# A change to a kernel

A Trainium2 kernel in Tile. Each change is traced through the code before it is run; then its result is given, and at the end why.

## The inputs

From the reference program:

~~~python
kernel_name = 'mk_macaron_d4_jaxref_r8_7e680e'
~~~

The reference program's inputs, by name, type and shape:

~~~text
L0_attn_x: float32 [4, 1024, 128]
L0_attn_Wq: float32 [128, 128]
L0_attn_Wk: float32 [128, 128]
L0_attn_Wv: float32 [128, 128]
L0_attn_Wfc: float32 [128, 128]
L0_ffn_router_w: float32 [8, 128]
L0_ffn_w1: float32 [8, 512, 128]
L0_ffn_b1: float32 [8, 512]
L0_ffn_w2: float32 [8, 128, 512]
L0_ffn_b2: float32 [8, 128]
L1_attn_w_qkv: float32 [128, 384]
L1_attn_w_out: float32 [128, 128]
L1_attn_b_out: float32 [128]
L1_ffn_w_gate: int32 [384, 128]
L1_ffn_w_up: int32 [384, 128]
L1_ffn_w_down: int32 [128, 384]
L2_attn_Wq: float32 [128, 128]
L2_attn_bq: float32 [128]
L2_attn_Wk: float32 [128, 128]
L2_attn_bk: float32 [128]
L2_attn_Wv: float32 [128, 128]
L2_attn_bv: float32 [128]
L2_attn_gamma: float32 []
L2_ffn_router_w: float32 [128, 8]
L2_ffn_router_b: float32 [8]
L2_ffn_w1: float32 [8, 128, 512]
L2_ffn_b1: float32 [8, 512]
L2_ffn_w2: float32 [8, 512, 128]
L2_ffn_b2: float32 [8, 128]
L3_attn_time_maa_x: float32 [128]
L3_attn_time_maa_w: float32 [128]
L3_attn_time_maa_k: float32 [128]
L3_attn_time_maa_v: float32 [128]
L3_attn_time_maa_r: float32 [128]
L3_attn_time_maa_g: float32 [128]
L3_attn_time_maa_w1: float32 [128, 160]
L3_attn_time_maa_w2: float32 [5, 32, 128]
L3_attn_time_decay: float32 [128]
L3_attn_time_decay_w1: float32 [128, 64]
L3_attn_time_decay_w2: float32 [64, 128]
L3_attn_time_faaaa: float32 [16, 8]
L3_attn_W_r: float32 [128, 128]
L3_attn_W_k: float32 [128, 128]
L3_attn_W_v: float32 [128, 128]
L3_attn_W_g: float32 [128, 128]
L3_attn_W_o: float32 [128, 128]
L3_attn_ln_gamma: float32 [128]
L3_attn_ln_beta: float32 [128]
L3_ffn_W_r: float32 [128, 128]
L3_ffn_W_k: float32 [128, 128]
L3_ffn_W_v: float32 [128, 128]
L3_ffn_mu_r: float32 [128]
L3_ffn_mu_k: float32 [128]
~~~

## The kernel

This version passes the check below. Parts that the changes do not touch are left out, as marked.

~~~python
import math
from contextlib import ExitStack
import numpy as np
import concourse.bass as bass
import concourse.tile as tile
from concourse import mybir
from concourse._compat import with_exitstack
F32 = mybir.dt.float32
I32 = mybir.dt.int32
AF = mybir.ActivationFunctionType
ALU = mybir.AluOpType
AX = mybir.AxisListType
P = 128
B, S, D = 4, 1024, 128
NH, HD = 16, 8
NE, FC = 8, 4
NT = S // P
HALF = 512
GROUP = 2
GT = GROUP * NT
SLOTS = P
BLOCKS = (GT * P * 2 + NE * (SLOTS - 1)) // SLOTS
MOE_W = 2 * FC * P + FC + D
HIDC = 3
LN_EPS = 1e-5
GN_EPS = 1e-5 * 64
L2_EPS = 1e-6
STAGES = ("l0", "l1_attn", "l2", "l3")
def _pack(items):
    cols = []
    for _, a in items:
        a = np.asarray(a)
        a = a.reshape(a.shape[0], -1)
        if a.shape[0] < P:
            a = np.concatenate([a, np.zeros((P - a.shape[0], a.shape[1]), a.dtype)], 0)
        cols.append(a)
    return np.ascontiguousarray(np.concatenate(cols, 1))
def _where(items):
    at, out = 0, {}
    for name, a in items:
        shape = np.shape(a)
        n = int(np.prod(shape[1:]))
        out[name] = (at, n, shape)
        at += n
    return out
# ... lines 46 to 50 left out
    c0 = [
        ("ident", np.eye(P, dtype=f)),
        ("mean", np.full((P, P), 1.0 / P, f)),
        ("rev", np.broadcast_to((8 - n8).astype(f), (P, 8))),
        ("below", (p[:, None] < p[None, :]).astype(f)),
        ("ones", np.ones((P, P), f)),
# ... lines 57 to 76 left out
    c3 = [
        ("sums", (h[:, None, None] == np.arange(32) - NH * turned).astype(f)),
        ("vrows", ((p % 32)[:, None, None] == NH * turned + h).astype(f)),
        ("bonus", (h[:, None] == p % NH).astype(f)),
        ("gcenter", np.eye(P, dtype=f) - (p[:, None] % NH == p % NH).astype(f) / HD),
        ("gmean", (p[:, None] % NH == n16).astype(f) / HD),
    ]
    return {"c0": c0, "c1": c1, "c2": c2, "c3": c3}
def _col(v):
    return np.asarray(v).reshape(-1, 1)
def _moe_pack(w1, w2, b1, b2):
    w2 = w2.reshape(FC, P, NE, D).transpose(1, 2, 0, 3).reshape(P, NE, FC * D)
    b1 = b1.reshape(NE, FC, P).transpose(2, 0, 1)
    return np.concatenate([w1, w2, b1, np.broadcast_to(b2, (P, NE, D))], 2)
def _packs(i):
    bc = np.broadcast_to
# ... lines 93 to 98 left out
    wv = i["L0_attn_Wv"].T.reshape(D, NH, HD).transpose(0, 2, 1).reshape(D, D)
# ... lines 100 to 143 left out
    at = np.arange(P)
# ... lines 145 to 167 left out
class Macaron:
    def __init__(self, ctx, tc, x, out, packs, where):
        self.tc, self.nc = tc, tc.nc
        self.x, self.out, self.packs, self.where = x, out, packs, where
        pool = lambda name, bufs, **k: ctx.enter_context(tc.tile_pool(name=name, bufs=bufs, **k))
        self.res = pool("res", 1)
        self.wpool = pool("weights", 1)
        self.n = 0
    def name(self, s):
        self.n += 1
        return f"{s}_{self.n}"
    def t(self, pool, shape, tag, dtype=F32, **k):
        return pool.tile(shape, dtype, tag=tag, name=self.name(tag), **k)
    def psum(self, name, bufs):
        return self.tc.tile_pool(name=self.name(name), bufs=bufs, space=bass.MemoryType.PSUM, reuse_waits="tile")
    def mm(self, out, lhsT, rhs, start=True, stop=True):
        self.nc.tensor.matmul(out, lhsT, rhs, start=start, stop=stop)
    def load(self, name, pool=None, tag=None, pieces=1):
        src = self.packs[name]
        n = src.shape[1]
        sb = self.t(pool or self.wpool, [P, n], tag or name, dtype=src.dtype)
# ... lines 189 to 193 left out
        for part, (at, size, shape) in self.where[name].items():
# ... lines 195 to 199 left out
    def add_half(self, b, c, o):
        X = self.X[b]
        self.nc.vector.scalar_tensor_tensor(X[:, c], o, 0.5, X[:, c], ALU.mult, ALU.add)
    def centered(self, w, n):
        p = self.t(self.side, [P, HALF], "bank")[:, 0:n]
        self.mm(p, self.c0["center"], w)
        out = self.t(self.res, [P, n], "cw", bufs=4)
        self.nc.scalar.copy(out, p)
        return out
    def scales(self, pool, wp, sq, tag):
        var = self.t(pool, [P, NT], "bank")
        for i in range(NT):
            self.mm(var[:, i : i + 1], sq[:, i * P : (i + 1) * P], self.c0["mean"][:, 0:1])
        std = self.t(wp, [P, NT], tag + "std")
        self.nc.scalar.activation(std, var, AF.Sqrt, bias=self.eps_ln)
        r = self.t(wp, [P, NT], tag + "rstd")
        self.nc.vector.reciprocal(r, std)
        return r
    def route(self, ps, wp, m, batches, out):
        nc, c0 = self.nc, self.c0
        v = nc.vector
        mark = "abcd"[batches[0]]
        one = lambda shape, tag, dtype=F32: self.t(wp, shape, tag + mark, dtype, bufs=1)
        bank = lambda shape: self.t(ps, list(shape), "bank")
        rows = self.tc.dram_tile([GT * P, D], F32, name=self.name("rows"))
        L = one([P, GT, NE], "g_l")
        for n, b in enumerate(batches):
            X = self.X[b]
# ... lines 228 to 252 left out
        wide = lambda a: a.to_broadcast(full)
        rev = wide(c0["rev"].unsqueeze(1))
        pick = one([P, 2, GT, NE], "g_pick")
        at = one(full, "g_at")
        def top(L, n):
            top = small(f"g_m{n}")
            v.tensor_reduce(top, L, AX.X, ALU.max)
            v.tensor_tensor(at, L, wide(top), ALU.is_equal)
            v.tensor_tensor(at, at, rev, ALU.mult)
            first = small(f"g_f{n}")
            v.tensor_reduce(first, at, AX.X, ALU.max)
            v.tensor_tensor(pick[:, n], at, wide(first), ALU.is_equal)
            return top
# ... lines 266 to 276 left out
        tiles = counts[:, 1, :]
        upto = one([P, NE, GT], "g_upto")
        v.tensor_tensor_scan(upto.rearrange("p e i -> p (e i)"), c0["ones"], tiles, 0.0, ALU.mult, ALU.add)
        of = one([P, NE, 1], "g_of")
        v.tensor_reduce(of, tiles.rearrange("p (e i) -> p e i", i=GT), AX.X, ALU.add)
        sq = [P, NE, GT]
# ... lines 283 to 286 left out
        ends = one([P, NE, 1], "g_ends")
# ... lines 288 to 295 left out
        mine = one(all_, "g_mine")
        v.tensor_tensor(mine, pick, upto.rearrange("p e i -> p i e").unsqueeze(1).to_broadcast(all_), ALU.mult)
        slot = one([P, 2 * GT, 1], "g_slot", I32)
# ... lines 299 to 303 left out
        lane, col = one([P, 2 * GT, 1], "g_lane"), one([P, 2 * GT, 1], "g_col")
# ... lines 305 to 308 left out
        past = one(sh, "g_past")
# ... lines 310 to 322 left out
        held = bank((P, BLOCKS))
# ... lines 324 to 327 left out
            v.tensor_tensor(lanes, c0["lane"].unsqueeze(1).to_broadcast(sh), lane[:, c].to_broadcast(sh), ALU.is_equal)
# ... lines 329 to 348 left out
        out.update(rows=rows, source=source, target=target, expert=expert, p1=p1, p2=p2)
        yield 2
    def experts(self, ps, wp, weights, func, plan):
        nc = self.nc
        SP = mybir.EngineType.SP
        rows, source, target, expert = (plan[k] for k in ("rows", "source", "target", "expert"))
        res = plan["res"] = self.tc.dram_tile([2 * GT * P + BLOCKS * P, D], F32, name=self.name("res"))
        group = self.name("scatter")
        at = lambda ap: bass.IndirectOffsetOnAxis(ap=ap, axis=0)
        bank = lambda shape: self.t(ps, list(shape), "bank")
        def down(k, w, h):
            o = bank((P, D))
            for fc in range(FC):
                self.mm(o, h[:, fc, :], w[:, (FC + fc) * P : (FC + fc + 1) * P], start=fc == 0, stop=fc == FC - 1)
            y = self.t(wp, [P, D], "e_y", bufs=6)
            nc.vector.tensor_tensor(y, o, w[:, MOE_W - D :], ALU.add)
            ins = nc.gpsimd.indirect_dma_start(
                out=res[:, :], out_offset=at(target[:, k : k + 1]), in_=y, in_offset=None
            )
            self.tc.declare_no_dep(ins.ins, group=group, reason="the slots of a group have rows of their own")
            self.tc.add_to_no_dep_group(group, ins.ins)
# ... lines 370 to 382 left out
            nc.tensor.transpose(tp, xg, self.c0["ident"])
# ... lines 384 to 395 left out
        yield 1
    def combine(self, ps, wp, batches, plan):
        nc = self.nc
        for n, b in enumerate(batches):
# ... lines 400 to 412 left out
                    nc.tensor.transpose(tp[:, j, :], y[1][:, i, :], self.c0["ident"])
                self.add_half(b, slice(h * HALF, (h + 1) * HALF), tp.rearrange("p i t -> p (i t)"))
            yield 6
    def l0_attn(self, ps, wp, m, b):
        nc = self.nc
        v = nc.vector
        X = self.X[b]
        scale = 1.0 / math.sqrt(HD)
        bank = lambda shape=(P, HALF): self.t(ps, list(shape), "bank")
        sq = self.t(wp, [P, S], "sq", bufs=1)
# ... lines 423 to 429 left out
        def projected(i):
            pq = bank((P, 3 * D))
            self.mm(pq, X[:, i * P : (i + 1) * P], m["wqkvc"])
            qkv = self.t(wp, [P, 3, D], "qkv", bufs=3)
            nc.scalar.mul(qkv.rearrange("p a b -> p (a b)"), pq, r[:, i : i + 1])
            return qkv
# ... lines 436 to 449 left out
        def summed(qkv, ex):
            sm = self.t(wp, [P, NH, 1], "sm")
            v.tensor_reduce(sm, ex, AX.X, ALU.add)
            v.reciprocal(sm, sm)
            values = qkv[:, 2, :].rearrange("p (d t) -> p d t", d=HD)
            sh = [P, NH, HD, NH]
            pv = self.t(wp, sh, "prod", bufs=3)
            v.tensor_tensor(pv, ex.unsqueeze(2).to_broadcast(sh), values.unsqueeze(1).to_broadcast(sh), ALU.mult)
            o = self.t(wp, [P, NH, HD], "o")
            v.tensor_reduce(o, pv, AX.X, ALU.add)
            v.tensor_tensor(o, o, sm.to_broadcast([P, NH, HD]), ALU.mult)
            return o.rearrange("p h d -> p (h d)")
# ... lines 462 to 474 left out
            nc.tensor.transpose(oT, o, self.c0["ident"])
# ... lines 476 to 482 left out
    def l1_weights(self):
        nc = self.nc
        with self.tc.tile_pool(name="l1int", bufs=1) as ip:
            raw = self.load("l1f", ip)
            out = {}
            for k, r in raw.items():
                out[k] = self.t(self.wpool, [P, HIDC, P], f"l1f_{k}")
                flat = r if len(r.shape) == 2 else r.rearrange("p a b -> p (a b)")
                nc.vector.tensor_scalar(
                    out[k].rearrange("p a b -> p (a b)"), flat, float(np.float32(1.0 / 127.0)), None, ALU.mult
                )
        return out
    def l1_ffn(self, ps, wp, m, b):
        nc, c0 = self.nc, self.c0
        X = self.X[b]
        bank = lambda shape=(P, HALF): self.t(ps, list(shape), "bank")
        halves = [slice(h * HALF, (h + 1) * HALF) for h in range(2)]
        sq, xc = self.t(wp, [P, S], "sq", bufs=1), self.t(wp, [P, S], "xc", bufs=1)
# ... lines 501 to 529 left out
    def l1_attn(self, m, c1):
        nc = self.nc
        scale = HD ** -0.5
        LEAD, RING = 11, 4
        v = nc.vector
        PE = mybir.EngineType.PE
        with ExitStack() as ctx:
            enter = ctx.enter_context
            wp = enter(self.tc.tile_pool(name="l1a", bufs=2))
# ... lines 539 to 554 left out
            ons, dense = {}, {}
            def project(w, x):
                o = two()
                for h in range(2):
                    self.mm(o[:, h * HALF : (h + 1) * HALF], w, x[:, h * HALF : (h + 1) * HALF])
                return o
            def prepare(b):
                c, X = self.c0, self.X[b]
                cen = project(c["center"], X)
# ... lines 564 to 599 left out
            def spread(n):
                b, g4 = n // 4, n % 4
                for tag, to in (("qd", qz), ("kd", kz)):
                    for g in range(4):
                        at, of = 32 * g + 1, (4 * g4 + g) * HD
                        nc.sync.dma_start(out=to[n % RING][at : at + HD, :], in_=dense[b, tag][of : of + HD, :])
                nc.gpsimd.tensor_copy(
                    va[n % RING][:, :, :, 1 : 1 + HD],
                    dense[b, "vd"][:, :, 32 * g4 : 32 * g4 + 32].rearrange("p t (h d) -> p t h d", d=HD),
                )
            def greatest(unit, pair, nm):
                n, (c, it, h) = unit // 16, (unit // 8, unit % 8 // 2, unit % 2)
                at = (c % 2 * 4 + it) * P
                s = two((P, 2, HALF))
                for j in range(2):
                    rows = slice(64 * pair + 32 * j, 64 * pair + 32 * j + 32)
                    self.mm(s[:, j, :], qz[n % RING][rows, at : at + P], kz[n % RING][rows, h * HALF : (h + 1) * HALF])
                v.tensor_reduce(nm[:, it, h, 2 * pair : 2 * pair + 2], s, AX.X, ALU.max, negate=True)
            def shifted(chunk, nm, qm):
                top = tops[chunk % 2]
                v.tensor_tensor(top[:, :, :, 0], nm[:, :, 0, :], nm[:, :, 1, :], ALU.min)
                yield
                tp = two((P, HALF))
                for i in range(4):
                    nc.tensor.transpose(
                        tp[:, i * P : (i + 1) * P], top[:, i].rearrange("p g r -> p (g r)"), self.c0["ident"]
                    )
                at = chunk % 2 * HALF
                v.tensor_tensor(qm, qz[chunk // 2 % RING][:, at : at + HALF], tp, ALU.add)
                yield
            def scores(unit, pair, qm, es):
                n, jt = unit // 16, unit % 8
                for j in range(2):
                    g = 2 * pair + j
                    rows = slice(32 * g, 32 * g + 32)
                    s = self.t(p2, [P, HALF], "s")
                    self.mm(s, kz[n % RING][rows, jt * P : (jt + 1) * P], qm[rows, :])
                    es[g] = self.t(wp, [P, HALF], "e", bufs=10)
                    nc.scalar.activation(es[g], s, AF.Exp, scale=scale)
            def values(unit, o, es, half):
                n, jt = unit // 16, unit % 8
                c = slice(half * HALF // 2, (half + 1) * HALF // 2)
                for g in range(4):
                    self.mm(
                        o[32 * g : 32 * g + 32, c], va[n % RING][:, jt, g, :], es[g][:, c],
                        start=jt == 0 and half == 0, stop=jt == NT - 1 and half == 1,
                    )
            def normalized(chunk, o):
# ... lines 648 to 667 left out
                if g4 == 3:
# ... lines 669 to 681 left out
                    X = self.X[b]
# ... lines 683 to 720 left out
    def l2_decay(self, ps, wp, m, c2):
        nc = self.nc
        v = nc.vector
        one = lambda shape, tag: self.t(wp, shape, tag, bufs=1)
        gp = one([P, 8], "gp")
# ... lines 726 to 728 left out
        G = one([P, P], "G")
# ... lines 730 to 739 left out
    def l2_attn(self, ps, wp, m, decay, b):
        nc, c0 = self.nc, self.c0
        v = nc.vector
        X = self.X[b]
        gp, G, grow = decay
        bank = lambda shape=(P, HALF): self.t(ps, list(shape), "bank")
        halves = [slice(h * HALF, (h + 1) * HALF) for h in range(2)]
        sq, xc = self.t(wp, [P, S], "sq", bufs=1), self.t(wp, [P, S], "xc", bufs=1)
# ... lines 748 to 754 left out
        xn, q, k = (self.t(wp, [P, S], tag, bufs=1) for tag in ("xn", "q", "k"))
# ... lines 756 to 773 left out
        for i in range(NT):
            c = slice(i * P, (i + 1) * P)
            kvp = bank((P, 2 * D))
            self.mm(kvp, xn[:, c], m["wkv"])
            kv = self.t(wp, [P, 3 * D], "kv", bufs=3)
            v.tensor_tensor(kv[:, 0 : 2 * D], m["bkv"], kvp, ALU.add)
            nc.vector.memset(kv[:, 2 * D :], 1.0)
            ks = self.t(wp, [P, D], "ks", bufs=3)
            v.tensor_scalar(ks, kv[:, 0:D], 0.0, G[:, P - 1 : P], ALU.max, ALU.mult)
            ap = bank((P, P))
            self.mm(ap, k[:, c], q[:, i, :])
# ... lines 785 to 787 left out
            for j in range(2):
                self.mm(nd[:, j, :], kv[:, (1 + j) * D : (2 + j) * D], at, stop=state is None)
                if state is not None:
                    self.mm(nd[:, j, :], state[:, j * D : (j + 1) * D], qs[:, i, :], start=False)
            if i < NT - 1:
                sp = bank((P, 2 * D))
                self.mm(sp, ks, kv[:, D:])
                new = self.t(wp, [P, 2 * D], "state", bufs=3)
                if state is None:
                    v.tensor_copy(new, sp)
                else:
                    v.scalar_tensor_tensor(new, state, gp[:, 7:8], sp, ALU.mult, ALU.add)
                state = new
            den = self.t(wp, [P, P], "den", bufs=3)
            v.tensor_scalar(den, nd[:, 1, :], L2_EPS, None, ALU.add)
            v.reciprocal(den, den)
            y = self.t(wp, [P, P], "y")
            v.tensor_tensor(y, den, nd[:, 0, :], ALU.mult)
            v.tensor_tensor(X[:, c], X[:, c], y, ALU.add)
            yield 5
    def normed(self, ps, wp, b, h, before):
        nc, c0 = self.nc, self.c0
        x = self.X[b][:, h * HALF : (h + 1) * HALF]
        cen = self.t(ps, [P, HALF], "bank")
        self.mm(cen, c0["center"], x)
        sq, xc = self.t(wp, [P, HALF], "n_sq", bufs=1), self.t(wp, [P, HALF], "n_xc", bufs=1)
        nc.scalar.activation(sq, cen, AF.Square)
        nc.scalar.copy(xc, cen)
        var = self.t(ps, [P, 4], "bank")
        for i in range(4):
            self.mm(var[:, i : i + 1], sq[:, i * P : (i + 1) * P], c0["mean"][:, 0:1])
        std, r = self.t(wp, [P, 4], "n_std"), self.t(wp, [P, 4], "n_r")
        nc.scalar.activation(std, var, AF.Sqrt, bias=self.eps_ln)
        nc.vector.reciprocal(r, std)
        bc = self.t(ps, [P, 4, P], "bank")
        for i in range(4):
            self.mm(bc[:, i, :], r[:, i : i + 1].to_broadcast([P, P]), c0["ident"])
        xn = self.t(wp, [P, HALF + 1], "xn")
        if before is None:
            nc.gpsimd.memset(xn[:, 0:1], 0.0)
        else:
            nc.gpsimd.tensor_copy(xn[:, 0:1], before[:, HALF:])
        nc.vector.tensor_tensor(xn[:, 1:], xc, bc.rearrange("p i t -> p (i t)"), ALU.mult)
        return xn
    def l3_ffn_weights(self, m):
        v, t = self.nc.vector, lambda n, tag: self.t(self.res, [P, n], tag)
        out = {}
        for k in "rk":
            rest = t(1, f"rest_{k}")
            v.tensor_scalar(rest, m["mu" + k], -1.0, 1.0, ALU.mult, ALU.add)
            for part, by in (("now", m["mu" + k]), ("past", rest)):
                out[part + k] = t(P, f"{part}_{k}")
                v.tensor_scalar(out[part + k], m["w" + k], by, None, ALU.mult)
        out["wv"] = t(P, "half_wv")
        v.tensor_scalar(out["wv"], m["wv"], 0.5, None, ALU.mult)
        return out
    def l3_ffn(self, ps, wp, m, b):
        nc = self.nc
        bank = lambda: self.t(ps, [P, HALF], "bank")
        xn = None
        for h in range(2):
            X = self.X[b][:, h * HALF : (h + 1) * HALF]
            xn = self.normed(ps, wp, b, h, xn)
            yield 3
            x, xp = xn[:, 1:], xn[:, 0:HALF]
            def mixed(k):
                o = bank()
                self.mm(o, m["now" + k], x, stop=False)
                self.mm(o, m["past" + k], xp, start=False)
                return o
            r, k, y = (self.t(wp, [P, HALF], tag, bufs=1) for tag in ("r", "k", "y"))
            k2 = self.t(wp, [P, HALF], "kv")
            nc.scalar.activation(k, mixed("k"), AF.Relu)
            nc.scalar.activation(k2, k, AF.Square)
            nc.scalar.activation(r, mixed("r"), AF.Sigmoid)
            yield 4
            o = bank()
            self.mm(o, m["wv"], k2)
            nc.vector.tensor_tensor(y, r, o, ALU.mult)
            nc.gpsimd.tensor_tensor(X, X, y, ALU.add)
            yield 2
    def l3_time_weights(self, m):
        v, t = self.nc.vector, lambda tag: self.t(self.res, [P, P], tag)
        out = dict(m)
        for k in ("lng", "lnb"):
            out["o" + k] = t("wo_" + k)
            v.tensor_scalar(out["o" + k], m["wo"], m[k], None, ALU.mult)
        return out
    def l3_time(self, ps, wave, wp, m, c3, b):
        nc = self.nc
        v, act, pool = nc.vector, nc.scalar.activation, nc.gpsimd
        bank = lambda shape=(P, HALF): self.t(ps, list(shape), "bank")
        four = lambda: [self.t(wave, [P, HALF], "wave") for _ in range(4)]
        one = lambda tag, rows=P, bufs=1: self.t(wp, [rows, HALF], tag, bufs=bufs)
        xn = carry = None
        for h in range(2):
            X = self.X[b][:, h * HALF : (h + 1) * HALF]
            xn = self.normed(ps, wp, b, h, xn)
            yield 3
            x, xp = xn[:, 1:], xn[:, 0:HALF]
            xx, xxx = one("xx"), one("xxx")
            pool.tensor_tensor(xx, xp, x, ALU.subtract)
            v.scalar_tensor_tensor(xxx, xx, m["maa"][:, 0:1], x, ALU.mult, ALU.add)
            lo, hi = one("lo"), one("hi", 32)
            lp = bank()
            self.mm(lp, m["w1"][:, 0:P], xxx)
            act(lo, lp, AF.Tanh)
            hp = bank((32, HALF))
            self.mm(hp, m["w1"][:, P : P + 32], xxx)
            act(hi, hp, AF.Tanh)
            yield 4
            mp = four()
            for f in range(4):
                rows = slice(32 * f, 32 * f + 32)
                self.mm(mp[f], m["w2"][rows, :], lo[rows, :])
            def mixed(f, mp):
                t = one("mix", bufs=3)
                v.scalar_tensor_tensor(t, mp, m["maa"][:, f + 1 : f + 2], xx, ALU.add, ALU.mult)
                pool.tensor_tensor(t, t, x, ALU.add)
                return t
            def project(w, x_in, rows=P):
                o = bank((rows, HALF))
                self.mm(o, w, x_in)
                return o
            dt, wdec, k, r, g, vals = one("dt", 64), one("wdec"), one("k"), one("r"), one("g"), one("vals")
            act(dt, project(m["dw1"], mixed(0, mp[0]), 64), AF.Tanh)
            nc.scalar.copy(k, project(m["wk"], mixed(1, mp[1])))
            yield 3
            act(wdec, project(m["dw2"], dt), AF.Exp, bias=m["td"])
            act(wdec, wdec, AF.Exp, scale=-1.0)
            nc.scalar.copy(vals, project(m["wv"], mixed(2, mp[2])))
            nc.scalar.copy(r, project(m["wr"], mixed(3, mp[3])))
            yield 3
            gp = bank()
            self.mm(gp, m["w2l"], hi)
            act(g, project(m["wg"], mixed(4, gp)), AF.Silu)
            ruk, y = one("ruk"), one("y")
            v.scalar_tensor_tensor(ruk, r, m["u"], k, ALU.mult, ALU.mult)
            v.tensor_tensor(y, vals, project(c3["bonus"], ruk), ALU.mult)
            yield 3
            acc = bank()
            last, carry = carry, self.t(wp, [P, HD], "carry")
            for w in range(2):
                vb = four()
                for q in range(4):
                    rows = slice(32 * q, 32 * q + 32)
                    self.mm(vb[q], c3["vrows"][rows, w, :], vals[rows, :])
                zs = []
                for q in range(4):
                    j = 4 * w + q
                    kv = one("kv", bufs=2)
                    v.tensor_tensor(kv, k, vb[q], ALU.mult)
                    st = self.t(wp, [P, HALF + 1], "st", bufs=3)
                    if last is None:
                        pool.memset(st[:, 0:1], 0.0)
                    else:
                        pool.tensor_copy(st[:, 0:1], last[:, j : j + 1])
                    v.tensor_tensor_scan(
                        st[:, 1:], wdec, kv, 0.0 if last is None else last[:, j : j + 1], ALU.mult, ALU.add
                    )
                    if h == 0:
                        pool.tensor_copy(carry[:, j : j + 1], st[:, HALF:])
                    z = one("z", bufs=6)
                    pool.tensor_tensor(z, st[:, 0:HALF], r, ALU.mult)
                    zs.append(z)
                    yield 2
                for q in range(4):
                    self.mm(acc[32 * q : 32 * q + 32, :], c3["sums"][:, w, :], zs[q], start=w == 0, stop=w == 1)
            v.tensor_tensor(y, y, acc, ALU.add)
            cen = project(c3["gcenter"], y)
            yc, sq = one("yc"), one("sq")
            act(sq, cen, AF.Square)
            nc.scalar.copy(yc, cen)
            var = bank((P, 4, NH))
            for i in range(4):
                self.mm(var[:, i, :], sq[:, i * P : (i + 1) * P], c3["gmean"])
            std, rs = self.t(wp, [P, 4, NH], "gstd"), self.t(wp, [P, 4, NH], "grs")
            act(std, var, AF.Sqrt, bias=self.eps_gn)
            v.reciprocal(rs, std)
            wide = self.t(wp, [P, 4, HD, NH], "gwide", bufs=1)
            nc.scalar.copy(wide, rs.unsqueeze(2).to_broadcast([P, 4, HD, NH]))
            yield 3
            bc = bank((P, 4, P))
            for i in range(4):
                self.mm(bc[:, i, :], wide[:, i].rearrange("p j h -> p (j h)"), self.c0["ident"])
            v.tensor_tensor(yc, yc, bc.rearrange("p i t -> p (i t)"), ALU.mult)
            pool.tensor_tensor(yc, yc, g, ALU.mult)
            o = bank()
            self.mm(o, m["olnb"], g, stop=False)
            self.mm(o, m["olng"], yc, start=False)
            v.tensor_tensor(X, X, o, ALU.add)
            yield 3
    def lanes(self, *lanes):
        lanes = [list(lane) for lane in lanes]
        clock, active, done = [0.0] * len(lanes), [None] * len(lanes), set()
        while any(lanes) or any(active):
            ready = []
            for n, lane in enumerate(lanes):
                if active[n] is None and lane and done.issuperset(lane[0][1]):
                    name, _, start = lane.pop(0)
                    active[n] = (name, start())
                    clock[n] = max(clock[n], min([clock[o] for o in range(len(lanes)) if o != n and active[o]] or [0]))
                if active[n]:
                    ready.append((clock[n], n))
            _, n = min(ready)
            cost = next(active[n][1], None)
            if cost is None:
                done.add(active[n][0])
                active[n] = None
            else:
                clock[n] += cost
    def macaron(self, name, moe, func, first, middle, last):
        weights, (side, main), wp = self.packs[name + "m"], (self.side, self.main), self.fp
        halves = [range(g, g + GROUP) for g in range(0, B, GROUP)]
        A, Z = halves
        plans = {}
        def task(kind, ps, n, half):
            plan = plans.setdefault((n, half), {})
            start = {
                "route": lambda: self.route(ps, wp, moe, half, plan),
                "experts": lambda: self.experts(ps, wp, weights, func, plan),
                "combine": lambda: self.combine(ps, wp, half, plan),
            }[kind]
            return lambda: (yield from start())
        key = lambda kind, n, half: f"{kind}{n}{half[0]}"
        t = lambda kind, ps, n, half, *after: (key(kind, n, half), after, task(kind, ps, n, half))
        by = lambda what, half: [f"{what}{b}" for b in half]
        front = [[(f"first{b}", (), lambda b=b: first(b)) for b in half] if first else [] for half in halves]
        before = [by("first", half) if first else [] for half in halves]
# ... lines 1017 to 1032 left out
    def run(self, stages):
        nc = self.nc
        self.X = []
        self.c0 = self.load("c0")
        for b in range(B):
            X = self.t(self.res, [P, S], f"x{b}")
# ... lines 1039 to 1042 left out
        self.eps_gn = self.t(self.res, [P, 1], "eps_gn")
# ... lines 1044 to 1050 left out
        def weights(name):
            if name not in have:
                have[name] = self.l1_weights() if name == "l1f" else self.load(name, tag=tags.get(name))
            return have[name]
        sb = lambda name, bufs=2, **k: self.tc.tile_pool(name=name, bufs=bufs, reuse_waits="tile", **k)
        for n, name in enumerate(stages):
# ... lines 1057 to 1059 left out
            if name in ("l0", "l2"):
                with self.psum("main", 4) as self.main, self.psum("side", 4) as self.side, sb(name + "moe") as self.fp:
                    moe = dict(weights(name + "s"))
                    moe["rwc"] = self.centered(moe["rw"], NE)
                    with ExitStack() as right:
                        enter = lambda name, bufs=2: right.enter_context(sb(name, bufs, side="right"))
                        l1f = lambda p: lambda b: self.l1_ffn(self.side, p, weights("l1f"), b)
                        m = dict(weights(name + "a"))
                        if name == "l0":
                            m["wqkvc"] = self.centered(m["wqkv"], 3 * D)
                            pa, pf = enter("l0a"), enter("l1f0")
                            attn = lambda b: self.l0_attn(self.side, pa, m, b)
                            self.macaron("l0", moe, AF.Gelu, None, attn, l1f(pf))
                        else:
                            pa, pf = enter("l2a"), enter("l1f1")
                            decay = self.l2_decay(self.side, pa, m, weights("c2"))
                            attn = lambda b: self.l2_attn(self.side, pa, m, decay, b)
                            self.macaron("l2", moe, AF.Relu, l1f(pf), attn, None)
            elif name == "l1_attn":
                with sb("ln1") as self.lnp:
                    self.l1_attn(weights("l1a"), weights("c1"))
            else:
                f, t, c3 = self.l3_ffn_weights(weights("l3f")), self.l3_time_weights(weights("l3a")), weights("c3")
                with ExitStack() as ctx:
                    wave = ctx.enter_context(self.psum("wave", 4))
                    def lane(name, side, batches):
                        ps, wp = ctx.enter_context(self.psum(name, 2)), ctx.enter_context(sb(name, side=side))
                        for b in batches:
                            yield f"ffn{b}0", (), lambda b=b: self.l3_ffn(ps, wp, f, b)
                            yield f"time{b}", (), lambda b=b: self.l3_time(ps, wave, wp, t, c3, b)
                            yield f"ffn{b}1", (), lambda b=b: self.l3_ffn(ps, wp, f, b)
                    self.lanes(lane("even", "left", range(0, B, 2)), lane("odd", "right", range(1, B, 2)))
        for b in range(B):
            nc.sync.dma_start(out=self.out[:, b * S : (b + 1) * S], in_=self.X[b])
@with_exitstack
def macaron_kernel(ctx: ExitStack, tc: tile.TileContext, x, out, packs, where, stages=STAGES):
    Macaron(ctx, tc, x, out, packs, where).run(stages)
def _build(inputs, stages=STAGES):
    import concourse.bacc as _bacc
    inputs = {k: np.asarray(v) for k, v in inputs.items()}
    nc = _bacc.Bacc("TRN2", target_bir_lowering=False, num_devices=1)
    arrays, packs, where = {}, {}, {}
    def given(name, a):
        arrays[name] = a
        return nc.dram_tensor(name, a.shape, mybir.dt.from_np(a.dtype), kind="ExternalInput").ap()
    x = given("in_x_dram", np.ascontiguousarray(inputs["L0_attn_x"].reshape(B * S, D).T))
    for name, items in _packs(inputs).items():
        packs[name] = given(f"in_{name}_dram", _pack(items))
        where[name] = _where(items)
    out = nc.dram_tensor("out_0_dram", (D, B * S), F32, kind="ExternalOutput").ap()
    with tile.TileContext(nc) as tc:
        macaron_kernel(tc, x, out, packs, where, stages)
    return nc, arrays
def kernel(**inputs):
    from concourse.bass_utils import run_bass_kernel_spmd as _run
    nc, arrays = _build(inputs)
    r = _run(nc, [arrays], core_ids=[0])
    got = r.results[0]["out_0_dram"]
    return np.ascontiguousarray(got.T).reshape(B, S, D)
~~~

## The check

Each version is built for the chip and then run in the instruction-level simulator with its race detector on. The run must end, and the outputs must be finite and agree with the reference within bounds. A version can fail by a data race, a semaphore race, a deadlock, NaN or inf, wrong values, a read of memory that it has not written, or a refusal by the build. The simulator fills memory that was never written with NaN and refuses most reads of bytes that still belong to an earlier tile. Tile gives a tile its slot at its first write; tiles of one tag take their slots in the order in which the code first writes them, while other ready work may be reordered; a deadlock over slots is found when the kernel is built.

## Change 1, to the kernel above

~~~diff
--- before.py
+++ after.py
@@ -805,18 +805,18 @@
             v.tensor_tensor(y, den, nd[:, 0, :], ALU.mult)
             v.tensor_tensor(X[:, c], X[:, c], y, ALU.add)
             yield 5
-    def normed(self, ps, wp, b, h, before):
+    def normed(self, ps, tmp, wp, b, h, before):
         nc, c0 = self.nc, self.c0
         x = self.X[b][:, h * HALF : (h + 1) * HALF]
         cen = self.t(ps, [P, HALF], "bank")
         self.mm(cen, c0["center"], x)
-        sq, xc = self.t(wp, [P, HALF], "n_sq", bufs=1), self.t(wp, [P, HALF], "n_xc", bufs=1)
+        sq, xc = self.t(tmp, [P, HALF], "n_sq"), self.t(tmp, [P, HALF], "n_xc")
         nc.scalar.activation(sq, cen, AF.Square)
         nc.scalar.copy(xc, cen)
         var = self.t(ps, [P, 4], "bank")
         for i in range(4):
             self.mm(var[:, i : i + 1], sq[:, i * P : (i + 1) * P], c0["mean"][:, 0:1])
-        std, r = self.t(wp, [P, 4], "n_std"), self.t(wp, [P, 4], "n_r")
+        std, r = self.t(tmp, [P, 4], "n_std"), self.t(tmp, [P, 4], "n_r")
         nc.scalar.activation(std, var, AF.Sqrt, bias=self.eps_ln)
         nc.vector.reciprocal(r, std)
         bc = self.t(ps, [P, 4, P], "bank")
@@ -824,48 +824,45 @@
             self.mm(bc[:, i, :], r[:, i : i + 1].to_broadcast([P, P]), c0["ident"])
         xn = self.t(wp, [P, HALF + 1], "xn")
         if before is None:
-            nc.gpsimd.memset(xn[:, 0:1], 0.0)
+            nc.vector.memset(xn[:, 0:1], 0.0)
         else:
-            nc.gpsimd.tensor_copy(xn[:, 0:1], before[:, HALF:])
+            nc.scalar.copy(xn[:, 0:1], before[:, HALF:])
         nc.vector.tensor_tensor(xn[:, 1:], xc, bc.rearrange("p i t -> p (i t)"), ALU.mult)
         return xn
     def l3_ffn_weights(self, m):
         v, t = self.nc.vector, lambda n, tag: self.t(self.res, [P, n], tag)
-        out = {}
+        out = dict(m)
         for k in "rk":
-            rest = t(1, f"rest_{k}")
-            v.tensor_scalar(rest, m["mu" + k], -1.0, 1.0, ALU.mult, ALU.add)
-            for part, by in (("now", m["mu" + k]), ("past", rest)):
-                out[part + k] = t(P, f"{part}_{k}")
-                v.tensor_scalar(out[part + k], m["w" + k], by, None, ALU.mult)
+            out["rest" + k] = t(1, f"rest_{k}")
+            v.tensor_scalar(out["rest" + k], m["mu" + k], -1.0, 1.0, ALU.mult, ALU.add)
         out["wv"] = t(P, "half_wv")
         v.tensor_scalar(out["wv"], m["wv"], 0.5, None, ALU.mult)
         return out
-    def l3_ffn(self, ps, wp, m, b):
+    def l3_ffn(self, ps, tmp, wp, m, b, h, seen):
         nc = self.nc
         bank = lambda: self.t(ps, [P, HALF], "bank")
-        xn = None
-        for h in range(2):
-            X = self.X[b][:, h * HALF : (h + 1) * HALF]
-            xn = self.normed(ps, wp, b, h, xn)
-            yield 3
-            x, xp = xn[:, 1:], xn[:, 0:HALF]
-            def mixed(k):
-                o = bank()
-                self.mm(o, m["now" + k], x, stop=False)
-                self.mm(o, m["past" + k], xp, start=False)
-                return o
-            r, k, y = (self.t(wp, [P, HALF], tag, bufs=1) for tag in ("r", "k", "y"))
-            k2 = self.t(wp, [P, HALF], "kv")
-            nc.scalar.activation(k, mixed("k"), AF.Relu)
-            nc.scalar.activation(k2, k, AF.Square)
-            nc.scalar.activation(r, mixed("r"), AF.Sigmoid)
-            yield 4
+        one = lambda tag: self.t(wp, [P, HALF], tag, bufs=1)
+        X = self.X[b][:, h * HALF : (h + 1) * HALF]
+        xn = seen[h] = self.normed(ps, tmp, wp, b, h, seen[h - 1] if h else None)
+        yield 5
+        x, xp = xn[:, 1:], xn[:, 0:HALF]
+        def mixed(k):
+            t = self.t(wp, [P, HALF], "mix")
+            nc.scalar.mul(t, xp, m["rest" + k])
+            nc.vector.scalar_tensor_tensor(t, x, m["mu" + k], t, ALU.mult, ALU.add)
             o = bank()
-            self.mm(o, m["wv"], k2)
-            nc.vector.tensor_tensor(y, r, o, ALU.mult)
-            nc.gpsimd.tensor_tensor(X, X, y, ALU.add)
-            yield 2
+            self.mm(o, m["w" + k], t)
+            return o
+        k, k2, r, y = one("t1"), one("t2"), one("t3"), one("t4")
+        nc.scalar.activation(k, mixed("k"), AF.Relu)
+        nc.scalar.activation(k2, k, AF.Square)
+        nc.scalar.activation(r, mixed("r"), AF.Sigmoid)
+        yield 4
+        o = bank()
+        self.mm(o, m["wv"], k2)
+        nc.vector.tensor_tensor(y, r, o, ALU.mult)
+        nc.gpsimd.tensor_tensor(X, X, y, ALU.add)
+        yield 3
     def l3_time_weights(self, m):
         v, t = self.nc.vector, lambda tag: self.t(self.res, [P, P], tag)
         out = dict(m)
@@ -873,110 +870,170 @@
             out["o" + k] = t("wo_" + k)
             v.tensor_scalar(out["o" + k], m["wo"], m[k], None, ALU.mult)
         return out
-    def l3_time(self, ps, wave, wp, m, c3, b):
+    def together(self, matmuls):
+        first = None
+        for out, lhsT, rhs, start, stop in reversed(matmuls):
+            i = self.nc.tensor.matmul(out, lhsT, rhs, start=start, stop=stop)
+            if first is None:
+                first = i.ins
+            else:
+                self.tc.add_manual_dep(
+                    i.ins, first.name, mybir.DependencyInfo(mybir.DependencyClass.NoSync, mybir.DependencyReason.DATA),
+                    reason="side by side",
+                )
+    def l3_prepare(self, ps, tmp, wp, m, c3, b, h, seen, out):
         nc = self.nc
         v, act, pool = nc.vector, nc.scalar.activation, nc.gpsimd
         bank = lambda shape=(P, HALF): self.t(ps, list(shape), "bank")
-        four = lambda: [self.t(wave, [P, HALF], "wave") for _ in range(4)]
         one = lambda tag, rows=P, bufs=1: self.t(wp, [rows, HALF], tag, bufs=bufs)
-        xn = carry = None
-        for h in range(2):
-            X = self.X[b][:, h * HALF : (h + 1) * HALF]
-            xn = self.normed(ps, wp, b, h, xn)
-            yield 3
-            x, xp = xn[:, 1:], xn[:, 0:HALF]
-            xx, xxx = one("xx"), one("xxx")
-            pool.tensor_tensor(xx, xp, x, ALU.subtract)
-            v.scalar_tensor_tensor(xxx, xx, m["maa"][:, 0:1], x, ALU.mult, ALU.add)
-            lo, hi = one("lo"), one("hi", 32)
-            lp = bank()
-            self.mm(lp, m["w1"][:, 0:P], xxx)
-            act(lo, lp, AF.Tanh)
-            hp = bank((32, HALF))
-            self.mm(hp, m["w1"][:, P : P + 32], xxx)
-            act(hi, hp, AF.Tanh)
-            yield 4
-            mp = four()
-            for f in range(4):
-                rows = slice(32 * f, 32 * f + 32)
-                self.mm(mp[f], m["w2"][rows, :], lo[rows, :])
-            def mixed(f, mp):
-                t = one("mix", bufs=3)
-                v.scalar_tensor_tensor(t, mp, m["maa"][:, f + 1 : f + 2], xx, ALU.add, ALU.mult)
+        xn = seen[h] = self.normed(ps, tmp, wp, b, h, seen[h - 1] if h else None)
+        yield 5
+        x, xp = xn[:, 1:], xn[:, 0:HALF]
+        xx, xxx = one("xx"), one("t1")
+        pool.tensor_tensor(xx, xp, x, ALU.subtract)
+        v.scalar_tensor_tensor(xxx, xx, m["maa"][:, 0:1], x, ALU.mult, ALU.add)
+        lo, hi = one("t2"), one("t3", 32)
+        lp = bank()
+        self.mm(lp, m["w1"][:, 0:P], xxx)
+        act(lo, lp, AF.Tanh)
+        hp = bank((32, HALF))
+        self.mm(hp, m["w1"][:, P : P + 32], xxx)
+        act(hi, hp, AF.Tanh)
+        yield 5
+        def mixed(fs):
+            mp = [bank() for _ in fs]
+            rows = [slice(32 * f, 32 * f + 32) for f in fs]
+            if fs == (4,):
+                self.mm(mp[0], m["w2l"], hi)
+            else:
+                self.together([(mp[i], m["w2"][rows[i], :], lo[rows[i], :], True, True) for i in range(2)])
+            ts = []
+            for i, f in enumerate(fs):
+                t = one("mix", bufs=2)
+                v.scalar_tensor_tensor(t, mp[i], m["maa"][:, f + 1 : f + 2], xx, ALU.add, ALU.mult)
                 pool.tensor_tensor(t, t, x, ALU.add)
-                return t
-            def project(w, x_in, rows=P):
-                o = bank((rows, HALF))
-                self.mm(o, w, x_in)
-                return o
-            dt, wdec, k, r, g, vals = one("dt", 64), one("wdec"), one("k"), one("r"), one("g"), one("vals")
-            act(dt, project(m["dw1"], mixed(0, mp[0]), 64), AF.Tanh)
-            nc.scalar.copy(k, project(m["wk"], mixed(1, mp[1])))
-            yield 3
-            act(wdec, project(m["dw2"], dt), AF.Exp, bias=m["td"])
-            act(wdec, wdec, AF.Exp, scale=-1.0)
-            nc.scalar.copy(vals, project(m["wv"], mixed(2, mp[2])))
-            nc.scalar.copy(r, project(m["wr"], mixed(3, mp[3])))
-            yield 3
-            gp = bank()
-            self.mm(gp, m["w2l"], hi)
-            act(g, project(m["wg"], mixed(4, gp)), AF.Silu)
-            ruk, y = one("ruk"), one("y")
-            v.scalar_tensor_tensor(ruk, r, m["u"], k, ALU.mult, ALU.mult)
-            v.tensor_tensor(y, vals, project(c3["bonus"], ruk), ALU.mult)
-            yield 3
-            acc = bank()
-            last, carry = carry, self.t(wp, [P, HD], "carry")
-            for w in range(2):
-                vb = four()
-                for q in range(4):
-                    rows = slice(32 * q, 32 * q + 32)
-                    self.mm(vb[q], c3["vrows"][rows, w, :], vals[rows, :])
-                zs = []
-                for q in range(4):
-                    j = 4 * w + q
-                    kv = one("kv", bufs=2)
-                    v.tensor_tensor(kv, k, vb[q], ALU.mult)
+                ts.append(t)
+            return ts
+        def project(w, x_in, rows=P):
+            o = bank((rows, HALF))
+            self.mm(o, w, x_in)
+            return o
+        dt = one("t4", 64)
+        wdec, k, vals, r = (one(tag) for tag in ("wdec", "k", "vals", "r"))
+        g, y = one("g", bufs=2), one("y", bufs=2)
+        td, tk = mixed((0, 1))
+        act(dt, project(m["dw1"], td, 64), AF.Tanh)
+        nc.scalar.copy(k, project(m["wk"], tk))
+        yield 5
+        act(wdec, project(m["dw2"], dt), AF.Exp, bias=m["td"])
+        act(wdec, wdec, AF.Exp, scale=-1.0)
+        tv, tr = mixed((2, 3))
+        nc.scalar.copy(vals, project(m["wv"], tv))
+        nc.scalar.copy(r, project(m["wr"], tr))
+        yield 5
+        (tg,) = mixed((4,))
+        act(g, project(m["wg"], tg), AF.Silu)
+        ruk = one("t1")
+        v.scalar_tensor_tensor(ruk, r, m["u"], k, ALU.mult, ALU.mult)
+        v.tensor_tensor(y, vals, project(c3["bonus"], ruk), ALU.mult)
+        out.update(wdec=wdec, k=k, vals=vals, r=r, g=g, y=y)
+        yield 4
+    def l3_recur(self, wave, ps, wp, c3, b, h, carries, given):
+        nc = self.nc
+        v, pool = nc.vector, nc.gpsimd
+        wdec, k, vals, r, y = (given[x] for x in ("wdec", "k", "vals", "r", "y"))
+        acc = self.t(ps, [P, HALF], "acc")
+        carry = carries[b] if h else self.t(wp, [P, HD], f"carry{b % 2}")
+        carries[b] = carry
+        for w in range(2):
+            zs = []
+            for pair in range(2):
+                js = [4 * w + 2 * pair + i for i in range(2)]
+                vb = [self.t(wave, [P, HALF], "wave") for _ in js]
+                rows = [slice(32 * (j % 4), 32 * (j % 4) + 32) for j in js]
+                self.together([(vb[i], c3["vrows"][rows[i], w, :], vals[rows[i], :], True, True) for i in range(2)])
+                kv = []
+                for i in range(2):
+                    kv.append(self.t(wp, [P, HALF], "kv", bufs=3))
+                    v.tensor_tensor(kv[i], k, vb[i], ALU.mult)
+                for i, j in enumerate(js):
                     st = self.t(wp, [P, HALF + 1], "st", bufs=3)
-                    if last is None:
-                        pool.memset(st[:, 0:1], 0.0)
+                    if h == 0:
+                        v.memset(st[:, 0:1], 0.0)
                     else:
-                        pool.tensor_copy(st[:, 0:1], last[:, j : j + 1])
+                        nc.scalar.copy(st[:, 0:1], carry[:, j : j + 1])
                     v.tensor_tensor_scan(
-                        st[:, 1:], wdec, kv, 0.0 if last is None else last[:, j : j + 1], ALU.mult, ALU.add
+                        st[:, 1:], wdec, kv[i], carry[:, j : j + 1] if h else 0.0, ALU.mult, ALU.add
                     )
                     if h == 0:
-                        pool.tensor_copy(carry[:, j : j + 1], st[:, HALF:])
-                    z = one("z", bufs=6)
+                        nc.scalar.copy(carry[:, j : j + 1], st[:, HALF:])
+                    z = self.t(wp, [P, HALF], "z", bufs=6)
                     pool.tensor_tensor(z, st[:, 0:HALF], r, ALU.mult)
                     zs.append(z)
-                    yield 2
-                for q in range(4):
-                    self.mm(acc[32 * q : 32 * q + 32, :], c3["sums"][:, w, :], zs[q], start=w == 0, stop=w == 1)
-            v.tensor_tensor(y, y, acc, ALU.add)
-            cen = project(c3["gcenter"], y)
-            yc, sq = one("yc"), one("sq")
-            act(sq, cen, AF.Square)
-            nc.scalar.copy(yc, cen)
-            var = bank((P, 4, NH))
-            for i in range(4):
-                self.mm(var[:, i, :], sq[:, i * P : (i + 1) * P], c3["gmean"])
-            std, rs = self.t(wp, [P, 4, NH], "gstd"), self.t(wp, [P, 4, NH], "grs")
-            act(std, var, AF.Sqrt, bias=self.eps_gn)
-            v.reciprocal(rs, std)
-            wide = self.t(wp, [P, 4, HD, NH], "gwide", bufs=1)
-            nc.scalar.copy(wide, rs.unsqueeze(2).to_broadcast([P, 4, HD, NH]))
-            yield 3
-            bc = bank((P, 4, P))
-            for i in range(4):
-                self.mm(bc[:, i, :], wide[:, i].rearrange("p j h -> p (j h)"), self.c0["ident"])
-            v.tensor_tensor(yc, yc, bc.rearrange("p i t -> p (i t)"), ALU.mult)
-            pool.tensor_tensor(yc, yc, g, ALU.mult)
-            o = bank()
-            self.mm(o, m["olnb"], g, stop=False)
-            self.mm(o, m["olng"], yc, start=False)
-            v.tensor_tensor(X, X, o, ALU.add)
-            yield 3
+                yield 4.5
+            self.together(
+                [(acc[32 * q : 32 * q + 32, :], c3["sums"][:, w, :], zs[q], w == 0, w == 1) for q in range(4)]
+            )
+        v.tensor_tensor(y, y, acc, ALU.add)
+        yield 1
+    def l3_finish(self, ps, wp, m, c3, b, h, given):
+        nc = self.nc
+        v, act, pool = nc.vector, nc.scalar.activation, nc.gpsimd
+        g, y = given["g"], given["y"]
+        bank = lambda shape=(P, HALF): self.t(ps, list(shape), "bank")
+        X = self.X[b][:, h * HALF : (h + 1) * HALF]
+        cen = bank()
+        self.mm(cen, c3["gcenter"], y)
+        sq, yc = self.t(wp, [P, HALF], "t1", bufs=1), self.t(wp, [P, HALF], "t2", bufs=1)
+        act(sq, cen, AF.Square)
+        nc.scalar.copy(yc, cen)
+        var = bank((P, 4, NH))
+        for i in range(4):
+            self.mm(var[:, i, :], sq[:, i * P : (i + 1) * P], c3["gmean"])
+        std, rs = self.t(wp, [P, 4, NH], "gstd"), self.t(wp, [P, 4, NH], "grs")
+        act(std, var, AF.Sqrt, bias=self.eps_gn)
+        v.reciprocal(rs, std)
+        wide = self.t(wp, [P, 4, HD, NH], "t3", bufs=1)
+        nc.scalar.copy(wide, rs.unsqueeze(2).to_broadcast([P, 4, HD, NH]))
+        yield 5
+        bc = bank((P, 4, P))
+        for i in range(4):
+            self.mm(bc[:, i, :], wide[:, i].rearrange("p j h -> p (j h)"), self.c0["ident"])
+        v.tensor_tensor(yc, yc, bc.rearrange("p i t -> p (i t)"), ALU.mult)
+        pool.tensor_tensor(yc, yc, g, ALU.mult)
+        o = bank()
+        self.mm(o, m["olnb"], g, stop=False)
+        self.mm(o, m["olng"], yc, start=False)
+        v.tensor_tensor(X, X, o, ALU.add)
+        yield 6
+    def layer3(self, f, t, c3):
+        sb = lambda name, bufs=2, **k: self.tc.tile_pool(name=name, bufs=bufs, reuse_waits="tile", **k)
+        with ExitStack() as ctx:
+            enter = ctx.enter_context
+            wave, accs, tail, prep = (
+                enter(self.psum(name, n)) for name, n in (("l3wave", 2), ("l3acc", 1), ("l3tail", 2), ("l3prep", 3))
+            )
+            tmp, even, rec = enter(sb("l3tmp")), enter(sb("l3even")), enter(sb("l3rec"))
+            odd, end = enter(sb("l3odd", side="right")), enter(sb("l3end", side="right"))
+            given, carries, seen = {}, {}, {}
+            start = lambda f, *a: lambda: f(*a)
+            units = [(b + i, h) for b in range(0, B, 2) for h in range(2) for i in range(2)]
+            fronts, recs, ends = ([], []), [], []
+            for b, h in units:
+                u = f"{b}{h}"
+                mine = given[b, h] = {}
+                wp = (even, odd)[b % 2]
+                s = [seen.setdefault((b, i), {}) for i in range(3)]
+                fronts[b % 2].extend([
+                    (f"ffn{u}0", (), start(self.l3_ffn, prep, tmp, wp, f, b, h, s[0])),
+                    (f"prepare{u}", (), start(self.l3_prepare, prep, tmp, wp, t, c3, b, h, s[1], mine)),
+                ])
+                recs.append((f"recur{u}", (f"prepare{u}",), start(self.l3_recur, wave, accs, rec, c3, b, h, carries, mine)))
+                ends.extend([
+                    (f"finish{u}", (f"recur{u}",), start(self.l3_finish, tail, end, t, c3, b, h, mine)),
+                    (f"ffn{u}1", (), start(self.l3_ffn, tail, tmp, end, f, b, h, s[2])),
+                ])
+            self.lanes(*fronts, recs, ends)
     def lanes(self, *lanes):
         lanes = [list(lane) for lane in lanes]
         clock, active, done = [0.0] * len(lanes), [None] * len(lanes), set()
@@ -1080,15 +1137,7 @@
                     self.l1_attn(weights("l1a"), weights("c1"))
             else:
                 f, t, c3 = self.l3_ffn_weights(weights("l3f")), self.l3_time_weights(weights("l3a")), weights("c3")
-                with ExitStack() as ctx:
-                    wave = ctx.enter_context(self.psum("wave", 4))
-                    def lane(name, side, batches):
-                        ps, wp = ctx.enter_context(self.psum(name, 2)), ctx.enter_context(sb(name, side=side))
-                        for b in batches:
-                            yield f"ffn{b}0", (), lambda b=b: self.l3_ffn(ps, wp, f, b)
-                            yield f"time{b}", (), lambda b=b: self.l3_time(ps, wave, wp, t, c3, b)
-                            yield f"ffn{b}1", (), lambda b=b: self.l3_ffn(ps, wp, f, b)
-                    self.lanes(lane("even", "left", range(0, B, 2)), lane("odd", "right", range(1, B, 2)))
+                self.layer3(f, t, c3)
         for b in range(B):
             nc.sync.dma_start(out=self.out[:, b * S : (b + 1) * S], in_=self.X[b])
 @with_exitstack
~~~

### Trace

1. Hunks in order.
- `normed`: new pool `tmp`. `n_sq`, `n_xc` go from bufs=1 per lane to bufs=2, shared by three lanes. The column-0 write of `xn` moves to VectorE/ScalarE.
- `l3_ffn_weights`: `now`/`past` are removed, `restk`, `restr` are kept, and `out = dict(m)`.
- `l3_ffn`: one half per call, `seen[h]`, tags `mix`, `t1`..`t4`, `xn`.
- `together`: matmuls are emitted reversed, with a manual NoSync edge.
- `l3_prepare`: tags `xx`, `t1`..`t4`, `mix`(2), `wdec`/`k`/`vals`/`r`(1), `g`/`y`(2).
- `l3_recur`: PSUM `acc`, `wave`; SBUF `carry0/1`, `kv`(3), `st`(3), `z`(6).
- `l3_finish`: `t1`..`t3` in `end`, banks in `tail`.
- `layer3`: PSUM 2+1+2+3, five SBUF pools, four lanes.
- `run`: calls `layer3`. Lines of `run`, `load` and `_packs` are left out.

2. PSUM count: 2+1+2+3 = 8 banks, which is the 8 per partition. `cen` is last read by `nc.scalar.copy(xc, cen)` before `bc` needs a slot, so two `tail` banks suffice in `normed` and in `l3_finish`. `mixed` holds two `prep` banks, and both are read before its lane yields.

3. SBUF per partition, at 2 KiB per [P,512] fp32 tile: `l3tmp` about 8 KiB, `l3even` and `l3odd` about 34 each, `l3rec` about 24, `l3end` about 17, in total about 117 KiB. The two old lanes held xn 4, n_* 4, xx/xxx/lo/hi 8, mix 6, six singles 12, ruk/y 4, kv 4, st 6, z 12, yc/sq/gwide 6, about 66 KiB each and 132 KiB together. The new total is smaller.

4. FFN arithmetic. Old: (w·mu)ᵀx + (w·rest)ᵀxp. New: `t = xp*rest`, `t = x*mu + t`, then wᵀt. The per-partition scalar lies on the contraction axis in both, so the sums agree. `m["muk"]` and `m["wk"]` survive through `dict(m)`, and `wv` is overwritten with the halved tile. A [P,1] SBUF scale is legal for ScalarE. `nc.scalar.copy(st[:, 0:1], carry[...])` is fp32 SBUF to SBUF.

5. Direction of the edge in `together`. The call is `add_manual_dep(i.ins, first.name, ...)`, where `first` is the matmul emitted first (the last of the list). If the edge makes each later matmul wait on `first`, it repeats program order. If it makes `first` wait on them, it goes against the order of the tag, since the code writes `vb[1]` first. Both slots of `wave` are free after `v.tensor_tensor(kv[i], k, vb[i], ...)` of the previous pair. The printed lines do not settle which direction the edge takes, so no finding rests on it.

6. `acc` quadrants: q = 3,2,1,0 write partitions 32q..32q+31 with `start` at w=0. The Trainium skill, PSUM — Partial Sum Buffer, states that the first-matmul flag clears the written-bits only on the quadrants written, so the four groups do not disturb each other in any order. The row-tiled pairs write two separate tiles `vb[0]`, `vb[1]` and `mp[0]`, `mp[1]`, which means two different banks.

7. Carry. At h=0 all eight columns j=0..7 are written by `nc.scalar.copy(carry[:, j : j + 1], st[:, HALF:])`. At h=1 `carries[b]` is read. Units run (0,0),(1,0),(0,1),(1,1),(2,0),(3,0),(2,1),(3,1), and the tags `carry0`, `carry1` have two slots each. Every read follows its write.

8. Emission order against `X`. `ffn000` updates half 0 of `X[0]` only after `xn` is formed, and `seen[0]` keeps the earlier `xn`, as the old loop did. In the end lane `ffn{u}1` follows `finish{u}`, which needs `recur{u}` and `prepare{u}`. `prepare01` reads half 1 of `X` and its own `s[1][0]`. The values stay as before as long as the `xn` tiles live.

9. Does `xn` fit its two slots in a front lane? `xn = self.t(wp, [P, HALF + 1], "xn")` takes the pool default `bufs=2` from `sb`. The even lane runs ffn000, prepare00, ffn010, prepare01, all with `wp = even`:
- ffn000 writes xn#1 (`s[0][0]`) in slot A.
- prepare00 writes xn#2 (`s[1][0]`) in slot B.
- ffn010 creates xn#3 with `before = seen[0]` = xn#1.
- prepare01 creates xn#4 with `before` = xn#2.

10. Releases. xn#1 is last read by `nc.scalar.copy(xn[:, 0:1], before[:, HALF:])` of ffn010, and that instruction writes xn#3. xn#2 is last read by the same line in prepare01, which writes xn#4. xn#3 needs a slot at its first write.
- Slot A comes free only after the copy into xn#3, which itself needs the slot of xn#3.
- Slot B comes free only after the copy into xn#4. Tiles of one tag are first written in code order, so xn#4 follows xn#3.
- Even out of order, xn#4 would need a slot while A and B are both held.
- The other writer, `nc.vector.tensor_tensor(xn[:, 1:], xc, bc...)`, also needs the slot, so it offers no way round.

Three tiles must be live in two slots, and the wait never clears.

11. The count against the passing code. There `l3_ffn` ran h=0 and h=1 in one loop, so xn#2 copied from xn#1 with nothing in between, and two slots were enough. `l3_time` then began with `before is None`. The interleaving ffn, prepare, ffn, prepare in `fronts[b % 2].extend([...])` raises the need to three, while the tag stays at two. The odd lane repeats the pattern at ffn110.

12. End lane, the same question. The order is ffn001 (xn#1, b=0), ffn101 (xn#2, b=1), ffn011 (xn#3, copies from #1), ffn111 (xn#4, copies from #2), all in pool `end` with two slots. xn#3 again finds both slots held by tiles whose last readers are the copy into xn#3 and a later copy. This is a second cycle of the same form.

13. Remaining tags.
- `t1` in prepare: `xxx` is last read by the `hp` matmul before `ruk` takes the slot.
- `wdec`, `k`, `vals`, `r` at bufs=1: prepare01 waits for recur00's reads, and recur00 depends only on prepare00 and its own pools.
- `y`, `g` at bufs=2 are released in `l3_finish`.
- `mix` has two tiles live at most: `td`, `tk` are read before `tv`, `tr`.
- `z` has four live of six, and `kv` two of three.
- `t1`, `t3` and `t4` mix shapes of at most 2 KiB, and a tag is sized to its largest tile.

None of these adds an earlier fault.

14. Weighing. The slot cycle on `xn` of steps 9 to 12 holds on every schedule, in both front lanes and in the end lane, and a deadlock over slots is found when the kernel is built. It therefore comes before any simulated access. The only rival is a builder refusal of the edge in `together`, which the printed lines do not show. The forecast is a deadlock at the first write of xn#3 in `ffn010` or `ffn110`.

Verdict before the run: it deadlocks (chance of passing: 3 in 100).

### Result

The version deadlocked.

~~~text
DeadlockException: Deadlock detected!
Tile xn_7111_25070 (needed by I-25071, InstTensorCopy from kernel.py::829) is waiting for a slot of tag 'xn' of pool 'l3even' (bufs=2); all of that tag's slots are held by xn_7004_24813, xn_7038_24901.
Tile xn_7134_25128 (needed by I-25129, InstTensorCopy from kernel.py::829) is waiting for a slot of tag 'xn' of pool 'l3odd' (bufs=2); all of that tag's slots are held by xn_7012_24836, xn_7052_24936.
Tile st_7363_25703 (needed by I-25704, InstTensorCopy from kernel.py::964) is waiting for a slot of tag 'st' of pool 'l3rec' (bufs=3); all of that tag's slots are held by st_7343_25655, st_7345_25660, st_7361_25698.
If the tiles on a line above must be live at the same time, raise bufs= for their tag or give some of them another tag.
  line 1164, in kernel: nc, arrays = _build(inputs)
  line 1159, in _build: with tile.TileContext(nc) as tc:
~~~

## Trying a fix

Steps 9 to 12 found it: `xn_7111` in `l3even` waits on `xn_7004` and `xn_7038`, and `xn_7134` in `l3odd` on `xn_7012` and `xn_7052`. `st_7363` likely only queues behind the stuck `prepare01`. A third `xn` slot is needed, set in `normed` for all three pools.

~~~diff
--- before.py
+++ after.py
@@ -823,5 +823,5 @@
         for i in range(4):
             self.mm(bc[:, i, :], r[:, i : i + 1].to_broadcast([P, P]), c0["ident"])
-        xn = self.t(wp, [P, HALF + 1], "xn")
+        xn = self.t(wp, [P, HALF + 1], "xn", bufs=3)
         if before is None:
             nc.vector.memset(xn[:, 0:1], 0.0)
~~~

With three slots the third `xn` is written while the first two live; its copy then ends the first, so the fourth finds a slot, in the front lanes and in `l3end`. The cost is about 2 KiB per partition in each of three pools, or 6 KiB on about 117. The main risk is a second slot cycle among the lanes, over `wdec`, `y`, `st` or the shared `l3tmp` and `l3prep`; the emission order makes it unlikely. Values should hold. Chance of passing: 85 in 100.

The patched version passed the check.

The run confirms the cause: with three slots the build finishes and the outputs agree; the patched version was not run on a chip. The patch cures the fault and gives up only space, with every part of the change kept. No run tested the slot for pool `end` alone. The cause's remark on `st_7363` was a guess marked likely, and agrees with this run, where no other line was altered.

## Why change 1 failed

The rule is the message's own: tiles of one tag that must be live at the same time need that many `bufs`, or another tag. The same allocation line stood in the kernel before the change, where `for h in range(2)` ran the two halves of one chain in succession, so at most two tiles were live at a first write.

On a chip. The build stops while the instructions are being ordered, so no program exists and nothing reaches a chip.

The trace in hindsight. Steps 9 to 11 decided it, with the right pools and tag. Step 13 is false in one detail: it lists `t1` among the tags that mix shapes, but every `t1` tile (`k`, `xxx`, `ruk`, `sq`) is `[P, HALF]`; of the three, only `t3` and `t4` mix shapes. The verdict does not rest on it.

The patched version keeps `together` unchanged, which settles the doubt of step 14: the builder accepts the edge. The end-lane cycle of step 12 is not in the message. The trace did not foresee the `st` line.

To carry over. When a change interleaves two chains that each carry a tile forward under one tag, list the tag's tiles in code order with each one's last reader and count how many are live at each first write. A copy from an old tile into a new tile of the same tag holds both, plus any tile written in between whose last reader comes later.
